# A change to a kernel

A Trainium2 kernel in Tile for eight cores. Each change is traced through the code before it is run; then its result is given, and at the end why.

## The reference

~~~python
import numpy as np
import jax
import jax.numpy as jnp
def _softmax(x, axis=-1):
    return jax.nn.softmax(x, axis=axis)
def _gelu(x):
    return jax.nn.gelu(x, approximate=True)
def _silu(x):
    return jax.nn.silu(x)
def _sigmoid(x):
    return jax.nn.sigmoid(x)
def _layernorm(x, axis=-1, eps=1e-05):
    m = jnp.mean(x, axis=axis, keepdims=True)
    v = jnp.var(x, axis=axis, keepdims=True)
    return (x - m) / jnp.sqrt(v + eps)
def _scatter_add(tgt, idx, src, axis=0):
    return tgt.at[idx].add(src)
def _segment_sum(src, seg, n):
    return jax.ops.segment_sum(src, seg, n)
kernel_name = 'mk_adj_resnorm_d2_adj_r2_957858'
def setup_float32(seed: int=0):
    np.random.seed(seed)
    _w = jnp.asarray
    def _rec_inputs():
        import jax
        import jax.numpy as jnp
        _gk = jax.random.key(0)
        x = -0.000125 + 0.9999 * jax.random.normal(jax.random.fold_in(_gk, 1), (16, 512, 512), jnp.float32)
        _a = jax.random.bernoulli(jax.random.fold_in(_gk, 2), 0.00390625, (16, 512, 512))
        _a = jnp.logical_or(_a, jnp.swapaxes(_a, -1, -2))
        _a = jnp.logical_or(_a, jnp.eye(512, dtype=bool))
        _af = _a.astype(jnp.float32)
        _af = _af * jax.random.uniform(jax.random.fold_in(_gk, 3), (16, 512, 512), jnp.float32, 0.05, 0.999994)
        adj = _af
        return (x, adj)
    x, adj = _rec_inputs()
    def _L0_gnn_setup():
        import jax, jax.numpy as jnp
        import numpy as np
        B, N, H, E = (64, 256, 512, 4)
        BN_EPS = 1e-05
        key = jax.random.key(0)
        ks = jax.random.split(key, 6)
        x = jax.random.normal(ks[0], (B, N, H), dtype=jnp.float32)
        adj = jax.random.uniform(ks[1], (B, N, N), dtype=jnp.float32)
        stdv = 1.0 / np.sqrt(H)
        expert_w = jax.random.uniform(ks[2], (E, H, H), minval=-stdv, maxval=stdv, dtype=jnp.float32)
        r_std = 1.0 / np.sqrt(H)
        router_w = jax.random.uniform(ks[3], (H, E), minval=-r_std, maxval=r_std, dtype=jnp.float32)
        router_b = jax.random.uniform(ks[4], (E,), minval=-r_std, maxval=r_std, dtype=jnp.float32)
        bn_gamma = jnp.ones((E, H), dtype=jnp.float32)
        bn_beta = jnp.zeros((E, H), dtype=jnp.float32)
        return {'x': x, 'adj': adj, 'router_w': router_w, 'router_b': router_b, 'expert_w': expert_w, 'bn_gamma': bn_gamma, 'bn_beta': bn_beta}
    _L0_gnn_all = _L0_gnn_setup()
    _L0_gnn_in = {k: v for k, v in _L0_gnn_all.items() if k in ('router_w', 'router_b', 'expert_w', 'bn_gamma', 'bn_beta')}
    del _L0_gnn_all
    def _L1_gnn_setup():
        import jax, jax.numpy as jnp
        import numpy as np
        NUM_HEADS = 16
        key = jax.random.key(0)
        ks = jax.random.split(key, 7)
        B, N, D = (16, 256, 512)
        return {'x': jax.random.normal(ks[0], (B, N, D), dtype=jnp.float32), 'spatial_encoding': jax.random.normal(ks[1], (B, N, N), dtype=jnp.float32), 'edge_encoding': jax.random.normal(ks[2], (B, N, N), dtype=jnp.float32), 'Wq': jax.random.normal(ks[3], (D, D), dtype=jnp.float32) * D ** (-0.5), 'Wk': jax.random.normal(ks[4], (D, D), dtype=jnp.float32) * D ** (-0.5), 'Wv': jax.random.normal(ks[5], (D, D), dtype=jnp.float32) * D ** (-0.5), 'Wo': jax.random.normal(ks[6], (D, D), dtype=jnp.float32) * D ** (-0.5)}
    _L1_gnn_all = _L1_gnn_setup()
    _L1_gnn_in = {k: v for k, v in _L1_gnn_all.items() if k in ('Wq', 'Wk', 'Wv', 'Wo')}
    del _L1_gnn_all
    return {'x': x, 'adj': adj, 'L0_gnn_router_w': _L0_gnn_in['router_w'], 'L0_gnn_router_b': _L0_gnn_in['router_b'], 'L0_gnn_expert_w': _L0_gnn_in['expert_w'], 'L0_gnn_bn_gamma': _L0_gnn_in['bn_gamma'], 'L0_gnn_bn_beta': _L0_gnn_in['bn_beta'], 'L1_gnn_Wq': _L1_gnn_in['Wq'], 'L1_gnn_Wk': _L1_gnn_in['Wk'], 'L1_gnn_Wv': _L1_gnn_in['Wv'], 'L1_gnn_Wo': _L1_gnn_in['Wo']}
def reference_float32(x, adj, L0_gnn_router_w, L0_gnn_router_b, L0_gnn_expert_w, L0_gnn_bn_gamma, L0_gnn_bn_beta, L1_gnn_Wq, L1_gnn_Wk, L1_gnn_Wv, L1_gnn_Wo):
    import jax
    import jax.numpy as jnp
    def _L0_gnn_ref(x, adj, router_w, router_b, expert_w, bn_gamma, bn_beta):
        import jax, jax.numpy as jnp
        import numpy as np
        B, N, H, E = (64, 256, 512, 4)
        BN_EPS = 1e-05
        scores = x.mean(axis=1) @ router_w + router_b
        top1 = jnp.argmax(scores, axis=-1)
        n_exp = expert_w.shape[0]
        W = expert_w[top1]
        support = jnp.einsum('bnh,bhk->bnk', x, W)
        out = jnp.einsum('bnm,bmk->bnk', adj, support)
        s = jax.ops.segment_sum(out.sum(axis=1), top1, num_segments=n_exp)
        ss = jax.ops.segment_sum((out * out).sum(axis=1), top1, num_segments=n_exp)
        cnt = jax.ops.segment_sum(jnp.ones_like(top1, dtype=out.dtype), top1, num_segments=n_exp) * out.shape[1]
        cnt = jnp.maximum(cnt, 1.0)[:, None]
        mean = s / cnt
        var = ss / cnt - mean * mean
        m = mean[top1][:, None, :]
        inv = jax.lax.rsqrt(var[top1][:, None, :] + BN_EPS)
        y = (out - m) * inv * bn_gamma[top1][:, None, :] + bn_beta[top1][:, None, :]
        return jax.nn.relu(y)
    def _L1_gnn_ref(x, spatial_encoding, edge_encoding, Wq, Wk, Wv, Wo):
        import jax, jax.numpy as jnp
        import numpy as np
        NUM_HEADS = 16
        B, N, D = x.shape
        H = NUM_HEADS
        hd = D // H
        scale = D ** (-0.5)
        def split_heads(t):
            return t.reshape(B, N, H, hd).transpose(0, 2, 1, 3)
        q = split_heads(x @ Wq.T)
        k = split_heads(x @ Wk.T)
        v = split_heads(x @ Wv.T)
        bias = (spatial_encoding + edge_encoding)[:, None]
        a = jnp.einsum('bhnd,bhmd->bhnm', q, k) * scale + bias
        row_nonzero = jnp.any(a != 0, axis=-1, keepdims=True)
        a = jnp.where(row_nonzero, a, -jnp.inf)
        p = jax.nn.softmax(a, axis=-1)
        p = jnp.where(jnp.isnan(p), 0.0, p)
        o = jnp.einsum('bhnm,bhmd->bhnd', p, v)
        o = o.transpose(0, 2, 1, 3).reshape(B, N, D)
        return o @ Wo.T
    x = _layernorm(x + _L0_gnn_ref(x, adj, L0_gnn_router_w, L0_gnn_router_b, L0_gnn_expert_w, L0_gnn_bn_gamma, L0_gnn_bn_beta), axis=-1)
    x = _layernorm(x + _L1_gnn_ref(x, adj, adj, L1_gnn_Wq, L1_gnn_Wk, L1_gnn_Wv, L1_gnn_Wo), axis=-1)
    return x
_drawn_inputs = setup_float32
def setup_float32(seed=0):
    import zlib
    import numpy as np
    out = dict(_drawn_inputs(seed))
    spreads = {'L0_gnn_bn_gamma': (1.0, 0.2), 'L0_gnn_bn_beta': (0.0, 0.1)}
    factors = {'L1_gnn_Wq': 3.478, 'L1_gnn_Wk': 3.484}
    for name, (base, spread) in spreads.items():
        noise = np.random.default_rng([zlib.crc32(name.encode()), seed]).standard_normal(out[name].shape)
        drawn = base * np.exp(spread * noise) if base else spread * noise
        out[name] = jnp.asarray(drawn.astype(out[name].dtype))
    for name, factor in factors.items():
        out[name] = (out[name] * factor).astype(out[name].dtype)
    return out
def setup_inputs():
    return {k: jnp.asarray(v).astype(jnp.bfloat16) for k, v in setup_float32(0).items()}
def reference(**inputs):
    out = reference_float32(**{k: v.astype(jnp.float32) for k, v in inputs.items()})
    return jax.tree.map(lambda v: v.astype(jnp.bfloat16), out)
~~~

## The kernel

This version passes the check below. Parts that the changes do not touch are left out, as marked.

~~~python
import contextlib
from collections import deque
import numpy as np
import concourse.bass as bass
from concourse import mybir
from concourse.kernels.custom_comms.operand import get_peer_info
from concourse.libnrt import ArmIdentity
F32 = mybir.dt.float32
BF16 = mybir.dt.bfloat16
I32 = mybir.dt.int32
AF = mybir.ActivationFunctionType
ALU = mybir.AluOpType
AX = mybir.AxisListType
PE = mybir.EngineType.PE
POOL = mybir.EngineType.Pool
ACT = mybir.EngineType.Activation
DVE = mybir.EngineType.DVE
SP = mybir.EngineType.SP
NB = 2
N = 512
D = 512
T = 4
NE = 4
NH = 16
HD = 32
BN_EPS = 1e-5
LN_EPS = 1e-5
LMID = 10.0
LDEV = 50.0
NG = 2 * T + 3
VMAX = 1e30
ADJ2 = 36.0
QK = 60.0
GROUPS = [list(range(8))]
def input_shard_spec():
    return {
        "x": (("core_a", "core_b", "hbm"), None, None),
        "adj": (("core_a", "core_b", "hbm"), None, None),
    }
def kernel(tc, ins, outs):
# ... lines 41 to 56 left out
    with contextlib.ExitStack() as st:
# ... lines 58 to 65 left out
        def bank(dt=F32):
            return ps[0].tile([128, 512 if dt == F32 else 1024], dt, name="s", tag="s")
        def olbank(dt=F32):
            return po.tile([128, 512 if dt == F32 else 1024], dt, name="ol", tag="ol")
        def fbank():
            return pf.tile([128, 512], F32, name="f", tag="f")
# ... lines 72 to 75 left out
        xn = [wp.tile([128, T, D], BF16, name=f"xn{b}", tag=f"A{b}") for b in range(NB)]
        an = [wp.tile([128, T, N], BF16, name=f"an{b}", tag=f"B{b}") for b in range(NB)]
        identf = cp.tile([128, 128], F32, name="identf")
        self32 = cp.tile([128, 16], F32, name="self32")
        rwb = cp.tile([128, T, NE], BF16, name="rwb")
        rbb = cp.tile([128, NE], BF16, name="rbb")
        gb = cp.tile([32, 128], BF16, name="gb")
        wraw = {}
        def load_w(w):
            wraw[w] = wp.tile([128, T, D], BF16, name=f"raw{w}", tag=f"R{w}")
            nc.sync.dma_start(out=wraw[w][:], in_=ins[f"L1_gnn_{w}"][:, :].rearrange("(t p) h -> p t h", p=128))
        nc.scalar.dma_start(out=identf[:], in_=ident_d[:, :])
        for b in range(NB):
            xv = x[b].rearrange("(t p) d -> p t d", p=128)
            av_ = adj[b].rearrange("(t p) m -> p t m", p=128)
            for dst, src in ((an[b], av_), (xn[b], xv)):
                if b == 0:
                    for i in range(2):
                        nc.sync.dma_start(out=dst[:, 2 * i : 2 * i + 2, :], in_=src[:, 2 * i : 2 * i + 2, :])
                else:
                    nc.sync.dma_start(out=dst[:], in_=src)
        for w in ("Wq", "Wk", "Wv"):
# ... lines 98 to 103 left out
        warm = cp.tile([128, 512], BF16, name="warm")
        nc.vector.memset(warm[:], 0.0)
        def warm_pe(n, mk=fbank, w=None):
            w = mk() if w is None else w
            for _ in range(n):
                nc.tensor.matmul(w[:], lhsT=warm[:, 0:128], rhs=warm[:], start=True, stop=True)
        warm_pe(6)
        ones_f = cp.tile([128, 128], F32, name="ones_f")
        nc.vector.memset(ones_f[:], 1.0)
        ones32 = cp.tile([128, 32], BF16, name="ones32")
        nc.vector.memset(ones32[:], 1.0)
        head32 = cp.tile([128, 32], BF16, name="head32")
# ... lines 116 to 118 left out
        inv_d = cp.tile([128, 1], BF16, name="inv_d")
        nc.vector.memset(inv_d[:], 1.0 / D)
        eps = cp.tile([128, 1], F32, name="eps")
        nc.vector.memset(eps[:], LN_EPS)
        identb = cp.tile([128, 128], BF16, name="identb")
        nc.vector.tensor_copy(identb[:], identf[:])
        rwf = cp.tile([128, T, NE], F32, name="rwf")
        nc.vector.tensor_copy(rwf[:], rwb[:])
        def rsqrt_ln(dst, src):
            nc.scalar.activation(dst, src, AF.Ln, bias=eps[:])
        def rsqrt_exp(dst):
            nc.scalar.activation(dst, dst, AF.Exp, scale=-0.5)
        def rsqrt_eps(dst, src):
            rsqrt_ln(dst, src)
            rsqrt_exp(dst)
        xT = [wp.tile([128, T, N], BF16, name=f"xT{b}", tag=f"X{b}") for b in range(NB)]
        aT = [wp.tile([128, T, N], BF16, name=f"aT{b}", tag=f"D{b}") for b in range(NB)]
        eT = [wp.tile([128, T, N], BF16, name=f"eT{b}") for b in range(NB)]
        oT = [wp.tile([128, T, N], BF16, name=f"oT{b}", tag=f"Z{b}") for b in range(NB)]
        tT = [wp.tile([128, T, N], BF16, name=f"tT{b}", tag=f"F{b}") for b in range(NB)]
        wsel = [wp.tile([128, T, D], BF16, name=f"wsel{b}", tag=f"C{b}") for b in range(NB)]
        ST = cp.tile([128, NB, T, 2], F32, name="ST")
        xs = cp.tile([128, NB, T], F32, name="xs")
        sc = cp.tile([1, NB, NE], F32, name="sc")
        oh1 = cp.tile([1, NB, NE], F32, name="oh1")
        oh = cp.tile([128, NB, NE], F32, name="oh")
        idx = cp.tile([1, NB], I32, name="idx")
        iota = self32[:, 10:14]
        def transpose4(src, outs_, t_outer):
            order = [(t, h) for t in range(T) for h in range(T)] if t_outer else [(t, h) for h in range(T) for t in range(T)]
            for t, h in order:
                nc.tensor.transpose(
                    outs_[h][:, t * 128 : (t + 1) * 128], src[:, t, h * 128 : (h + 1) * 128], identb[:]
                )
        def x_transpose(b):
            tps = [bank(BF16), olbank(BF16), olbank(BF16), bank(BF16)]
            transpose4(xn[b], tps, False)
            for h in range(T):
                nc.scalar.activation(xT[b][:, h, :], tps[h][:, 0:512], AF.Copy, accum_out=xs[:, b, h : h + 1])
        def adj_transpose(b):
            tps = [bank(BF16), olbank(BF16), bank(BF16), olbank(BF16)]
            transpose4(an[b], tps, b == 0)
            for m in range(T):
                if m % 2 and b == 0:
                    nc.scalar.activation(aT[b][:, m, :], tps[m][:, 0:512], AF.Copy)
                else:
                    nc.vector.tensor_copy(aT[b][:, m, :], tps[m][:, 0:512])
        def route(b):
# ... lines 167 to 174 left out
            mx = sp.tile([1, 1], F32, name="mx")
            nc.vector.tensor_reduce(mx[:], sc[:, b, :], axis=AX.X, op=ALU.max)
            pen = sp.tile([1, NE], F32, name="pen")
            nc.vector.tensor_scalar(pen[:], sc[:, b, :], mx[:], 4.0, op0=ALU.is_lt, op1=ALU.mult)
            nc.vector.tensor_tensor(pen[:], pen[:], iota[0:1, :], op=ALU.add)
            mi = sp.tile([1, 1], F32, name="mi")
# ... lines 181 to 189 left out
        def agg(b, hs=range(T), extra_dve=None):
            for h in hs:
                tps = bank()
                for m in range(T):
                    nc.tensor.matmul(
                        tps[:], lhsT=xn[b][:, m, h * 128 : (h + 1) * 128], rhs=aT[b][:, m, :],
                        start=m == 0, stop=m == T - 1,
                    )
                nc.vector.tensor_copy(tT[b][:, h, :], tps[:])
                if extra_dve:
                    extra_dve(h)
        def expert(b, extra_act=None, extra_dve=None):
            for k in range(T):
# ... lines 203 to 208 left out
                bs = sp.tile([128, 6], F32, name="bs")
# ... lines 210 to 216 left out
        rsw = {w: cp.tile([128, T], F32, name=f"rs{w}") for w in ("Wq", "Wk", "Wv")}
        def row_mean(w, t):
            junk = sp.tile([128, D], BF16, name="junk")
            nc.scalar.activation(junk[:], wraw[w][:, t, :], AF.Copy, scale=1.0 / D, accum_out=rsw[w][:, t : t + 1])
        def center(w, t, eng=nc.vector):
            eng.tensor_scalar(wraw[w][:, t, :], wraw[w][:, t, :], rsw[w][:, t : t + 1], None, op0=ALU.subtract)
        goodp = cp.tile([128, NG], F32, name="goodp")
        lacc = cp.tile([128, 256], F32, name="lacc")
        nc.gpsimd.memset(lacc[:], 0.0)
        aq = [wp.tile([128, 7, 1, N], BF16, name=f"aq{b}", tag=["G3", "G2"][b]) for b in range(NB)]
        def adj_square(b):
            for m in range(T):
                nc.gpsimd.tensor_tensor(aq[b][:, m, 0, :], aT[b][:, m, :], aT[b][:, m, :], op=ALU.mult)
        def adj_guard_mm():
            f = bank()
            for b in range(NB):
                for m in range(T):
                    for t in range(T):
                        nc.tensor.matmul(
                            f[:, b * T + t : b * T + t + 1], lhsT=aq[b][:, m, 0, t * 128 : (t + 1) * 128],
                            rhs=ones32[:, 0:1], start=b == 0 and m == 0 and t == 0,
                            stop=b == NB - 1 and m == T - 1 and t == T - 1,
                        )
            return f
        def adj_guard(f):
            arow = cp.tile([128, 2 * T], F32, name="arow")
            nc.vector.tensor_copy(arow[:], f[:, 0 : 2 * T])
            nc.vector.tensor_scalar(goodp[:, 0 : 2 * T], arow[:], ADJ2, None, op0=ALU.is_le)
            nc.vector.scalar_tensor_tensor(
                goodp[:, 0 : 2 * T], arow[:], 0.0, goodp[:, 0 : 2 * T], op0=ALU.is_gt, op1=ALU.mult
            )
        def exp_adj(b):
            for h in range(2):
                nc.scalar.activation(eT[b][:, 2 * h : 2 * h + 2], aT[b][:, 2 * h : 2 * h + 2], AF.Exp, scale=2.0)
# ... lines 251 to 261 left out
        for t in range(T):
            row_mean("Wq", t)
        agg(1, range(0, 2), extra_dve=lambda h: center("Wq", h))
        route(1)
        exp_adj(1)
        agg(1, range(2, 4), extra_dve=lambda h: center("Wq", h))
        for t in range(T):
            row_mean("Wk", t)
        gbT = cp.tile([128, 2, NE, T], F32, name="gbT")
        gsel = cp.tile([128, 2, NB, T], F32, name="gsel")
# ... lines 272 to 276 left out
        ohs = cp.tile([16, NE], F32, name="ohs")
        nc.vector.tensor_scalar(ohs[:], oh[0:16, 0, :], self32[0:16, 8:9], None, op0=ALU.mult)
        nc.vector.scalar_tensor_tensor(ohs[:], oh[0:16, 1, :], self32[0:16, 9:10], ohs[:], op0=ALU.mult, op1=ALU.add)
        oha = cp.tile([128, NE], F32, name="oha")
        with tc.collective(replica_groups=GROUPS, shared_outs=[oha[:]], sems=1) as cc:
            (recv,) = cc.sems
            inc = cc.remote_dma_broadcast_einops(oha[:], ohs[:], remote_sem=recv, repeat="R p f -> S (R p) f")
            cc.wait_inc(recv, inc, acquire=[oha[:]])
        def row_mean_v(k):
            row_mean("Wv", k)
            center("Wv", k, nc.gpsimd)
        expert(0, extra_act=row_mean_v, extra_dve=lambda k: center("Wk", k, nc.gpsimd if k == 3 else nc.vector))
        gps = olbank(BF16)
        nc.tensor.transpose(gps[:, 0:32], gb[:], identb[0:32, 0:32])
        gtmp = [cp.tile([128, 2, T, NE], F32, name=f"gtmp{b}") for b in range(NB)]
        match = cp.tile([128, NB], F32, name="match")
        mtmp = cp.tile([128, NB, NE], F32, name="mtmp")
        cnt = cp.tile([128, NB], F32, name="cnt")
        rcnt = cp.tile([128, NB], F32, name="rcnt")
        selm = cp.tile([128, NB, 8], F32, name="selm")
        def gsel_mul(b):
            nc.vector.tensor_tensor(
                gtmp[b][:], gbT[:].rearrange("p a e t -> p a t e"),
                oh[:, b, :].unsqueeze(1).unsqueeze(1).to_broadcast([128, 2, T, NE]), op=ALU.mult,
            )
        def gsel_sum(b):
            nc.vector.tensor_reduce(gsel[:, :, b, :], gtmp[b][:], axis=AX.X, op=ALU.add)
        def route_jobs(k):
            if k == 0:
                nc.vector.tensor_copy(gbT[:], gps[:, 0:32].rearrange("p (a e t) -> p a e t", a=2, e=NE))
                nc.vector.tensor_tensor(
                    mtmp[:], oh[:], oha[:].unsqueeze(1).to_broadcast([128, NB, NE]), op=ALU.mult
                )
            elif k == 1:
                gsel_mul(0)
                nc.vector.tensor_reduce(match[:], mtmp[:], axis=AX.X, op=ALU.add)
            elif k == 2:
                gsel_mul(1)
                gsel_sum(0)
        def count_jobs():
            cps = olbank()
            nc.tensor.matmul(cps[:, 0:NB], lhsT=ones_f[:], rhs=match[:], start=True, stop=True)
            yield lambda: nc.vector.tensor_scalar(cnt[:], cps[:, 0:NB], 0.125, 1.0 / N, op0=ALU.mult, op1=ALU.max)
            yield lambda: gsel_sum(1)
            yield lambda: nc.vector.reciprocal(rcnt[:], cnt[:])
            yield lambda: nc.vector.tensor_tensor(match[:], match[:], rcnt[:], op=ALU.mult)
            yield lambda: nc.vector.tensor_tensor(
                selm[:], match[:].unsqueeze(2).to_broadcast([128, NB, 8]),
                self32[:, 0:8].unsqueeze(1).to_broadcast([128, NB, 8]), op=ALU.mult,
            )
        expert(1, extra_dve=route_jobs)
        wT = {w: wp.tile([128, T, D], BF16, name=f"wT{w}") for w in ("Wq", "Wk", "Wv", "Wo")}
        def transpose_w(w, act=(1, 3), tiles=range(T), after=lambda: None, late=False):
            evacs = []
            for h in tiles:
# ... lines 332 to 334 left out
                if h in act:
                    evacs.append(lambda h=h, tp=tp: nc.scalar.activation(wT[w][:, h, :], tp[:, 0:512], AF.Copy))
                else:
                    evacs.append(lambda h=h, tp=tp: nc.vector.tensor_copy(wT[w][:, h, :], tp[:, 0:512]))
                if not late:
                    evacs.pop()()
                after()
            return lambda: [evac() for evac in evacs]
        transpose_w("Wo", act=range(T))
        sq = cp.tile([128, NB, T], F32, name="sq")
# ... lines 345 to 348 left out
        stm = cp.tile([16, 128], F32, name="stm")
        nc.vector.tensor_copy(stm[:], sps[0:16, 0:128])
        sta = cp.tile([128, 128], F32, name="sta")
        with tc.collective(replica_groups=GROUPS, shared_outs=[sta[:]], sems=1) as cc:
            (recv,) = cc.sems
            inc = cc.remote_dma_broadcast_einops(sta[:], stm[:], remote_sem=recv, repeat="R p f -> S (R p) f")
            cc.wait_inc(recv, inc, acquire=[sta[:]])
        jobs = deque(count_jobs())
        def next_job():
            if jobs:
                jobs.popleft()()
# ... lines 360 to 366 left out
        m2 = cp.tile([128, NB, T], F32, name="m2")
        mean = cp.tile([128, NB, T], F32, name="mean")
# ... lines 369 to 371 left out
        av = cp.tile([128, NB, T], F32, name="av")
        bv = cp.tile([128, NB, T], F32, name="bv")
        rs = cp.tile([128, NB, T], F32, name="rs")
        rsqrt_eps(rs[:], m2[:])
        nc.vector.tensor_tensor(bv[:], mean[:], gsel[:, 0], op=ALU.mult)
        transpose_w("Wv", act=(), tiles=range(2))
# ... lines 378 to 388 left out
        G = []
        ob = [wp.tile([128, T, D], BF16, name=f"ob{b}", tag=["RWv", "RWo"][b]) for b in range(NB)]
        oTn = [wp.tile([128, T, N], BF16, name=f"oTn{b}", tag=["RWq", "RWk"][b]) for b in range(NB)]
        zT = [wp.tile([128, T, N], BF16, name=f"zT{b}", tag=f"F{b}") for b in range(NB)]
        zs = [wp.tile([128, T, N], BF16, name=f"zs{b}", tag=f"C{b}") for b in range(NB)]
        qT = [wp.tile([128, T, N], BF16, name=f"qT{b}", tag=f"A{b}") for b in range(NB)]
        kT = [wp.tile([128, T, N], BF16, name=f"kT{b}", tag=f"B{b}") for b in range(NB)]
        V = [wp.tile([128, T, D], BF16, name=f"V{b}", tag=f"D{b}") for b in range(NB)]
        rstd = [cp.tile([128, T], F32, name=f"rstd{b}") for b in range(NB)]
        zq = {}
        ys = {}
        def y_tile(b, k):
            y = ys[b, k] = sp.tile([128, N], BF16, name="y", bufs=4)
            nc.scalar.activation(y[:], oT[b][:, k, :], AF.Relu, scale=av[:, b, k : k + 1], bias=bv[:, b, k : k + 1])
        for b in range(NB):
            zq[b] = wp.tile([128, 7, 1, N], BF16, name=f"zq{b}", tag=["G2", "G4"][b])[:, 0:T, 0]
        def y_tile2(b, k, eng):
            y = ys[b, k] = sp.tile([128, N], BF16, name="y", bufs=4)
            eng.tensor_scalar(
                y[:], oT[b][:, k, :], av[:, b, k : k + 1], bv[:, b, k : k + 1], op0=ALU.mult, op1=ALU.add
            )
            eng.tensor_scalar_max(y[:], y[:], 0.0)
        def z_tile(b, k, eng, eng2):
            eng.tensor_tensor(zT[b][:, k, :], ys.pop((b, k))[:], xT[b][:, k, :], op=ALU.add)
            if eng2 is not None:
                eng2.tensor_tensor(zq[b][:, k, :], zT[b][:, k, :], zT[b][:, k, :], op=ALU.mult)
        def stats_mm(b, f, ks=range(T), first=True, last=True):
            for k in ks:
                for t in range(T):
                    for i, src in enumerate((zT[b], zq[b])):
                        nc.tensor.matmul(
                            f[:, 2 * t + i : 2 * t + i + 1], lhsT=src[:, k, t * 128 : (t + 1) * 128],
                            rhs=inv_d[:], start=first and k == ks[0] and t == 0 and i == 0,
                            stop=last and k == ks[-1] and t == T - 1 and i == 1,
                        )
        mzs, vzs = {}, {}
        mhalf = cp.tile([128, T], F32, name="mhalf")
        nc.gpsimd.memset(mhalf[:], -0.5)
        def stats_dve(b, f):
            mz = f[:, 0 : 2 * T].rearrange("p (t i) -> p t i", i=2)
            mc = mzs[b] = cp.tile([128, T], F32, name=f"mz{b}")
            nc.vector.tensor_copy(mc[:], mz[:, :, 0])
            vz = vzs[b] = cp.tile([128, T], F32, name=f"vz{b}")
            nc.vector.tensor_tensor(vz[:], mz[:, :, 0], mc[:], op=ALU.mult)
            nc.vector.tensor_tensor(vz[:], mz[:, :, 1], vz[:], op=ALU.subtract)
        rbc = [wp.tile([128, N], F32, name=f"rbc{b}")[:] for b in range(NB)]
        ksq = wp.tile([128, T, N], BF16, name="ksq", tag="F0")
        qsq = wp.tile([128, T, N], BF16, name="qsq", tag="X0")
        qk_max = cp.tile([128, 2], F32, name="qk_max")
        def qk_square(d, w):
            src, dst = (qT, qsq) if w == "Wq" else (kT, ksq)
            nc.gpsimd.tensor_tensor(dst[:, d, :], src[1][:, d, :], src[1][:, d, :], op=ALU.mult)
        def qk_norms(w, f):
            src = qsq if w == "Wq" else ksq
            if w == "Wq":
                warm_pe(2, w=f)
            for d in range(T):
                nc.tensor.matmul(f[32 * d : 32 * d + 32, :], lhsT=head32[:], rhs=src[:, d, :], start=True, stop=True)
        def qk_norm_max(w, f):
            i = int(w == "Wq")
            nc.vector.tensor_reduce(qk_max[:, i : i + 1], f[:], axis=AX.X, op=ALU.max)
        def bcast_mm(b, f, ts=range(T)):
            for t in ts:
                nc.tensor.transpose(
                    f[:, t * 128 : (t + 1) * 128], rstd[b][:, t : t + 1].to_broadcast([128, 128]), identf[:]
                )
        def bcast_post(b, f):
            nc.vector.tensor_copy(rbc[b], f[:])
        def zscale(b):
            for k in range(T):
                nc.gpsimd.tensor_tensor(zs[b][:, k, :], zT[b][:, k, :], rbc[b], op=ALU.mult)
        def qk_mm(b, d, w, f):
            for h in range(T):
                nc.tensor.matmul(
                    f[:], lhsT=wT[w][:, h, d * 128 : (d + 1) * 128], rhs=zT[b][:, h, :], start=h == 0, stop=h == T - 1
                )
        def qk_post(b, d, w, f, rb=None, n=slice(0, N)):
            dst = qT if w == "Wq" else kT
            nc.vector.tensor_tensor(dst[b][:, d, n], f[:, n], (rbc[b] if rb is None else rb)[:, n], op=ALU.mult)
        def v_mm(b, t, f, hs=range(T)):
            for h in hs:
                nc.tensor.matmul(
                    f[:], lhsT=zT[b][:, h, t * 128 : (t + 1) * 128], rhs=wT["Wv"][:, h, :], start=h == 0, stop=h == T - 1
                )
        def v_post(b, t, f):
            nc.vector.tensor_scalar(V[b][:, t, :], f[:], rstd[b][:, t : t + 1], None, op0=ALU.mult)
        def wo_mm(b, t, f, ds=range(T), first=True, last=True):
            for d in ds:
                nc.tensor.matmul(
                    f[:], lhsT=oTn[b][:, d, t * 128 : (t + 1) * 128], rhs=wT["Wo"][:, d, :],
                    start=first and d == ds[0], stop=False if not last else d == ds[-1],
                )
        def res_mm(b, t, f):
            for k in range(T):
                nc.tensor.matmul(
                    f[:, k * 128 : (k + 1) * 128], lhsT=zs[b][:, k, t * 128 : (t + 1) * 128], rhs=identb[:],
                    start=k == 0, stop=False,
                )
        lnv = {}
        mvs = cp.tile([128, NB * T, 3], F32, name="mvs")
        def ln_copy(b, t, f):
            z2 = sp.tile([128, D], BF16, name="z2", bufs=4)
            lnv[b, t] = z2, mvs[:, b * T + t]
            nc.vector.tensor_copy(z2[:], f[:])
        def ln_stats(b, t, src=None):
            z2, mvt = lnv[b, t]
            bs = sp.tile([128, 6], F32, name="lbs")
            nc.vector.bn_stats(bs[:], z2[:])
            nc.vector.bn_aggr(mvt[:, 0:2], bs[:])
        def ln_act(b, t):
            mvt = lnv[b, t][1]
            rsqrt_eps(mvt[:, 2:3], mvt[:, 1:2])
        def ln_out(b, t, eng, cols=slice(0, D), pop=True):
            z2, mvt = lnv.pop((b, t)) if pop else lnv[b, t]
            eng.tensor_scalar(
                ob[b][:, t, cols], z2[:, cols], mvt[:, 0:1], mvt[:, 2:3], op0=ALU.subtract, op1=ALU.mult
            )
        outv = out[:, :, :].rearrange("(r b) (t p) c -> b p r t c", b=NB, p=128)
        def root_wait(arm, which, cc, recv):
            base = arm.logical - arm.logical % 8
            total = 0
            for s in range(1, 8):
                total += get_peer_info(pa_of[base + s], pa_of[base]).peer_dma_mask.bit_count()
            cc.wait_inc(recv, total * len(which), acquire=[G[i][:] for i in which])
        def send(i, cc, recv, wait=False):
            g = G[i]
            b, t0, nt, cols = chunks[i]
            for arm in tc.SwitchCoreId([POOL], n=128):
                r = arm.logical % 8
                root = pa_of[arm.logical - r]
                if r == 0:
                    cc.wait_entry_barrier(synchronizes=[g[:]])
                    if wait:
                        root_wait(arm, [i], cc, recv)
                else:
                    info = get_peer_info(arm.pa, root)
                    dst, src = g[:, r - 1], ob[b][:, t0 : t0 + nt, cols]
                    if nt > 1:
                        dst, src = dst.rearrange("p t c -> p (t c)"), src.rearrange("p t c -> p (t c)")
                    else:
                        dst, src = dst[:, 0], src[:, 0]
                    cc.remote_dma(
                        dst, src, remote_sem=recv, pid=info.peer_pid, routing_id=info.peer_routing_id,
                        dma_engine_mask=info.peer_dma_mask,
                    )
            nc.sync.dma_start(
                out=outv[b, :, 0, t0 : t0 + nt, cols], in_=ob[b][:, t0 : t0 + nt, cols], cond=pid == 0
            )
        def receive(which, cc, recv):
            for arm in tc.SwitchCoreId([POOL], n=128):
                if arm.logical % 8 == 0:
                    root_wait(arm, which, cc, recv)
            store(which)
        def store(which):
            for i in which:
                b, t0, nt, cols = chunks[i]
                for t in range(nt):
                    nc.sync.dma_start(out=outv[b, :, 1:8, t0 + t, cols], in_=G[i][:, :, t], cond=pid == 0)
        plan, early, dve_jobs, act_jobs, rx_jobs = {}, {}, {}, {}, {}
        def run_pe(g):
            if g not in plan:
                warm_pe(2)
            for mm, post, mk in plan.pop(g, []):
                f = mk()
                mm(f)
                early.setdefault(g, []).append(lambda post=post, f=f: post(f, g))
        def run(jobs, g):
            for fn in jobs.pop(g, []):
                fn()
        def unit(g, mm, post, mk=fbank):
            plan.setdefault(g, []).append((mm, post, mk))
        def qk_unit(g, b, d, w, mk=fbank):
            unit(g, lambda f: qk_mm(b, d, w, f), lambda f, g: qk_post(b, d, w, f), mk)
        def v_unit(g, b, t, mk=fbank):
            unit(g, lambda f: v_mm(b, t, f), lambda f, g: v_post(b, t, f), mk)
        def act_rsqrt(g, dst, src):
            act_jobs.setdefault((g, 0), []).append(lambda: rsqrt_ln(dst, src))
            act_jobs.setdefault((g, 1), []).append(lambda: rsqrt_exp(dst))
        def wo_unit(g, b, t):
            def mm(f):
                res_mm(b, t, f)
                wo_mm(b, t, f, first=False)
            def post(f, g):
                ln_copy(b, t, f)
                done = g + 2
                if g == 30:
                    done = g + 1
                    ln_stats(b, t)
                else:
                    dve_jobs.setdefault(g, []).append(lambda: ln_stats(b, t))
                mvt = lnv[b, t][1]
                if b:
                    act_rsqrt(done, mvt[:, 2:3], mvt[:, 1:2])
                elif t % 2:
                    pair = mvs[:, t - 1 : t + 1]
                    act_rsqrt(g + 2, pair[:, :, 2:3], pair[:, :, 1:2])
                else:
                    return
                def finish():
                    if b == 0:
                        ln_out(b, t - 1, nc.vector)
                    ln_out(b, t, nc.vector)
                    cc = opened[0]
                    for i, (cb, t0, nt, _) in enumerate(chunks):
                        if (cb, t0 + nt - 1) == (b, t):
                            send(i, cc, cc.sems[i], wait=i == 0)
                            if i == 0:
                                rx_jobs.setdefault(g + 5, []).append(lambda: store([0]))
                                continue
                            rx_jobs.setdefault({23: 27, 26: 30}.get(g, len(groups) + (g == 30)), []).append(lambda i=i: receive([i], cc, cc.sems[i]))
                dve_jobs.setdefault(done, []).append(finish)
            unit(g, mm, post)
        groups = []
        for q in range(T):
            for n0 in (0, 256):
                for m0 in (0, 2):
                    groups.append((0, n0, 256, q, range(m0, m0 + 2)))
        for n0, nw in ((0, 256), (256, 128), (384, 128)):
            for q in range(T):
                for m0 in range(0, T, 512 // nw):
                    groups.append((1, n0, nw, q, range(m0, m0 + 512 // nw)))
        pool_steps = range(18, 30)
        pool_steps2 = (20, 22, 24, 26)
        p2s, ols = {}, {}
        def scores(g):
            b, n0, nw, q, ms = groups[g]
            pair = ps[1].tile([128, 2, 512], F32, name="s2")
            tiles = [pair[:, 0], pair[:, 1], bank()[:], bank()[:]]
            for i, m in enumerate(ms):
                for j in range(4):
                    nc.tensor.matmul(
                        tiles[j][:, i * nw : (i + 1) * nw],
                        lhsT=kT[b][32 * j : 32 * j + 32, q, m * 128 : (m + 1) * 128],
                        rhs=qT[b][32 * j : 32 * j + 32, q, n0 : n0 + nw],
                        start=True, stop=True,
                    )
            return pair[:], tiles[2], tiles[3]
        def probs(g, tiles):
            b, n0, nw, q, ms = groups[g]
            nm = len(ms)
            p = pp.tile([128, 4, nm, nw], BF16, name="p", bufs=2)
            p2 = pp.tile([128, 4, nm, nw], BF16, name="p2", bufs=4)
            for e, j in enumerate((1, 2, 3)):
                if e:
                    dst, src = p[:, j], tiles[e].rearrange("p (a n) -> p a n", a=nm)
                else:
                    dst, src = p[:, 0:2].rearrange("p h a n -> p h (a n)"), tiles[0]
                nc.scalar.activation(dst, src, AF.Exp, scale=float(D) ** -0.5)
                if j % 2:
                    shared = g in (pool_steps if j == 3 else pool_steps2)
                    step = nm // 2 if shared else 2
                    for i in range(0, nm, step):
                        (nc.gpsimd if shared and i else nc.vector).tensor_tensor(
                            p2[:, j - 1 : j + 1, i : i + step], p[:, j - 1 : j + 1, i : i + step],
                            eT[b][:, ms[0] + i : ms[0] + i + step, n0 : n0 + nw]
                            .unsqueeze(1).to_broadcast([128, 2, step, nw]),
                            op=ALU.mult,
                        )
                run(act_jobs, (g, e))
                if j == 1:
                    run(early, g)
            p2s[g] = p2
        def pv(g):
            b, n0, nw, q, ms = groups[g]
            if ms[0] == 0:
                ols[b, n0, q] = olbank()
            ol = ols[b, n0, q]
            p2 = p2s.pop(g)
            for i, m in enumerate(ms):
                for j in range(4):
                    h = 4 * q + j
                    nc.tensor.matmul(
                        ol[32 * j : 32 * j + 32, 0:nw], lhsT=V[b][:, m, h * 32 : h * 32 + 32], rhs=p2[:, j, i, :],
                        start=m == 0, stop=False,
                    )
                for j in range(4):
                    nc.tensor.matmul(
                        ol[32 * j : 32 * j + 32, nw : 2 * nw], lhsT=ones32[:], rhs=p2[:, j, i, :],
                        start=False, stop=m == T - 1,
                    )
        def ends_block(g):
            return 0 <= g and groups[g][4][-1] == T - 1
        lns = {}
        def norm_ln(g):
            b, n0, nw, q, ms = groups[g]
            ol = ols[b, n0, q]
            ln = sp.tile([128, nw], F32, name="ln", bufs=4)[:]
            lns[g] = ln, sp.tile([128, nw], F32, name="lr", bufs=3)
            nc.scalar.activation(ln, ol[:, nw : 2 * nw], AF.Ln, scale=float(np.exp(-LMID)))
        def norm_exp(g):
            ln, lr = lns[g]
            nc.scalar.activation(lr[:], ln, AF.Exp, scale=-1.0)
        def norm_mul(g):
            b, n0, nw, q, ms = groups[g]
            ol = ols.pop((b, n0, q))
            ln, lr = lns.pop(g)
            nc.vector.scalar_tensor_tensor(
                oTn[b][:, q, n0 : n0 + nw], ol[:, 0:nw], float(np.exp(-LMID)), lr[:], op0=ALU.mult, op1=ALU.mult
            )
            if b == 0:
                nc.gpsimd.tensor_tensor(lacc[:, 0:nw], lacc[:, 0:nw], lr[:], op=ALU.add)
        flag = cp.tile([1, NG], F32, name="flag")
        flags = cp.tile([1, 8, NG], F32, name="flags")
        nbad = cp.tile([1, 1], I32, name="nbad")
        lmx = cp.tile([128, 3], F32, name="lmx")
        def flag_check():
            nc.vector.tensor_tensor(lmx[:, 1:2], qk_max[:, 0:1], qk_max[:, 1:2], op=ALU.mult)
            nc.vector.tensor_reduce(lmx[:, 2:3], mvs[:, 0:T, 1], axis=AX.X, op=ALU.add)
            for i, bound in ((0, np.exp(LDEV)), (1, QK**2 * D), (2, VMAX)):
                nc.vector.tensor_scalar(
                    goodp[:, NG - 3 + i : NG - 2 + i], lmx[:, i : i + 1], float(bound), None, op0=ALU.is_le
                )
        def flag_mm(f):
            warm_pe(3, w=f)
            nc.tensor.matmul(f[0:1, 0 : NG], lhsT=ones_f[:, 0:1], rhs=goodp[:], start=True, stop=True)
        def flag_post(f):
            nc.vector.tensor_copy(flag[:], f[0:1, 0 : NG])
            flag_inc.append(flag_bcast(opened[0]))
        flag_inc = []
        def flag_bcast(cc):
            return cc.remote_dma_broadcast_einops(
                flags[:], flag[:], remote_sem=cc.sems[len(G)], repeat="R p f -> S p R f"
            )
        def flag_recv(cc, inc):
            cc.wait_inc(cc.sems[len(G)], inc, acquire=[flags[:]])
            total = sp.tile([1, 1], F32, name="total")
            nc.vector.tensor_reduce(total[:], flags[:].rearrange("p r f -> p (r f)"), axis=AX.X, op=ALU.add)
            nc.vector.tensor_scalar(nbad[:], total[:], -1.0, 8.0 * 128 * (NG), op0=ALU.mult, op1=ALU.add)
        def slow_path():
            scale = float(D) ** -0.5
            for b in range(NB):
                ad = wp.tile([128, T, N], BF16, name=f"ad{b}", tag=f"eT{b}")
                nc.sync.dma_start(out=ad[:], in_=adj[b].rearrange("(t p) m -> p t m", p=128))
                for t in range(T):
                    rows = slice(t * 128, (t + 1) * 128)
                    for q in range(T):
                        ol = olbank()
                        for j in range(4):
                            h = 4 * q + j
                            sps_ = bank()
                            nc.tensor.matmul(
                                sps_[:], lhsT=qT[b][32 * j : 32 * j + 32, q, rows], rhs=kT[b][32 * j : 32 * j + 32, q, :],
                                start=True, stop=True,
                            )
                            a = sp.tile([128, N], F32, name="slow_a", bufs=1)
                            nc.vector.scalar_tensor_tensor(
                                a[:], sps_[:], 0.5 * scale, ad[:, t, :], op0=ALU.mult, op1=ALU.add
                            )
                            mm = sp.tile([128, 4], F32, name="slow_m")
                            nc.vector.tensor_reduce(mm[:, 0:1], a[:], axis=AX.X, op=ALU.max)
                            nc.vector.tensor_reduce(mm[:, 1:2], a[:], axis=AX.X, op=ALU.min)
                            nc.vector.tensor_scalar(mm[:, 2:3], mm[:, 0:1], 0.0, None, op0=ALU.is_gt)
                            nc.vector.scalar_tensor_tensor(
                                mm[:, 2:3], mm[:, 1:2], 0.0, mm[:, 2:3], op0=ALU.is_lt, op1=ALU.max
                            )
                            nc.vector.tensor_scalar(mm[:, 1:2], mm[:, 0:1], -2.0, None, op0=ALU.mult)
                            nc.scalar.activation(a[:], a[:], AF.Exp, scale=2.0, bias=mm[:, 1:2], accum_out=mm[:, 3:4])
                            nc.vector.reciprocal(mm[:, 3:4], mm[:, 3:4])
                            nc.vector.tensor_tensor(mm[:, 3:4], mm[:, 3:4], mm[:, 2:3], op=ALU.mult)
                            pn = sp.tile([128, N], BF16, name="slow_p", tag="y", bufs=4)
                            nc.vector.tensor_scalar(pn[:], a[:], mm[:, 3:4], None, op0=ALU.mult)
                            pt = bank(BF16)
                            for m in range(T):
                                nc.tensor.transpose(
                                    pt[:, m * 128 : (m + 1) * 128], pn[:, m * 128 : (m + 1) * 128], identb[:]
                                )
                            pT = sp.tile([128, N], BF16, name="slow_pT", tag="junk")
                            nc.scalar.activation(pT[:], pt[:, 0:512], AF.Copy)
                            for m in range(T):
                                nc.tensor.matmul(
                                    ol[32 * j : 32 * j + 32, 0:128], lhsT=V[b][:, m, h * 32 : h * 32 + 32],
                                    rhs=pT[:, m * 128 : (m + 1) * 128], start=m == 0, stop=m == T - 1,
                                )
                        nc.vector.tensor_copy(oTn[b][:, q, rows], ol[:, 0:128])
                for t in range(T):
                    f = fbank()
# ... lines 765 to 769 left out
                    ln_out(b, t, nc.vector)
            with tc.collective(replica_groups=GROUPS, shared_outs=[g[:] for g in G], sems=1) as cc:
                for i in range(len(G)):
                    send(i, cc, cc.sems[0])
                receive(range(len(G)), cc, cc.sems[0])
        col = contextlib.ExitStack()
        opened = []
# ... lines 777 to 780 left out
        def kq0_mm(k):
            for w, dst in (("Wk", fk), ("Wq", fq)):
                nc.tensor.matmul(dst[:], lhsT=wT[w][:, k, 0:128], rhs=zT[0][:, k, :], start=k == 3, stop=k == 2)
# ... lines 784 to 800 left out
        stats_dve(0, f)
        rsqrt_eps(rstd[0][:], vzs[0][:])
        y_tile(1, 2)
        fv0 = bank()
# ... lines 805 to 824 left out
        qk_post(0, 1, "Wk", fk1)
        early[0] = [lambda: qk_post(0, 0, "Wq", fq, n=hi)]
        y_tile2(1, 3, nc.gpsimd)
        for k in range(T):
            z_tile(1, k, nc.gpsimd, nc.gpsimd)
        zscale(0)
        def stats_post(f, g):
            stats_dve(1, f)
            nc.gpsimd.tensor_scalar(rstd[1][:], vzs[1][:], LN_EPS, None, op0=ALU.add)
            nc.gpsimd.tensor_tensor(rstd[1][:], rstd[1][:], mhalf[:], op=ALU.pow)
# ... lines 835 to 839 left out
        qk_unit(5, 0, 2, "Wq")
        unit(6, lambda f: stats_mm(1, f), stats_post, bank)
        qk_unit(6, 0, 3, "Wk")
        unit(8, lambda f: bcast_mm(1, f), lambda f, g: bcast_post(1, f), bank)
        qk_unit(8, 0, 3, "Wq")
        dve_jobs[9] = [lambda: zscale(1)]
        for g, t in ((7, 0), (9, 1), (17, 2), (18, 3)):
            v_unit(g, 1, t)
        for i, g in enumerate((*range(10, 17), 19)):
            d, w = i // 2, ("Wk", "Wq")[i % 2]
            qk_unit(g, 1, d, w)
            dve_jobs.setdefault(g, []).append(lambda d=d, w=w: qk_square(d, w))
        for g, w in ((24, "Wk"), (25, "Wq")):
            unit(g, lambda f, w=w: qk_norms(w, f), lambda f, g, w=w: qk_norm_max(w, f))
        dve_jobs.setdefault(19, []).append(
            lambda: nc.vector.tensor_reduce(lmx[:, 0:1], lacc[:], axis=AX.X, op=ALU.max)
        )
        early[27] = [flag_check]
        unit(28, flag_mm, lambda f, g: flag_post(f))
        for g, b, t in ((20, 0, 0), (21, 0, 1), (22, 0, 2), (23, 0, 3), (26, 1, 0), (27, 1, 1), (30, 1, 2)):
            wo_unit(g, b, t)
        pv_steps = {g: (g - 3,) if g > 2 else () for g in range(24)}
        pv_steps[24] = (21, 22)
        last = len(groups) - 1
        for g in range(last + 1):
            if g == 10:
                for i, (_, _, nt, cols) in enumerate(chunks):
                    G.append(wp.tile([128, 7, nt, cols.stop - cols.start], BF16, name=f"G{i}"))
                cc = col.enter_context(
                    tc.collective(
                        replica_groups=GROUPS, shared_outs=[*(g_[:] for g_ in G), flags[:]], sems=len(G) + 1,
                        alternate_barrier_sems=True,
                    )
                )
                opened.append(cc)
            tiles = scores(g) if g else s0
            ended = None
            for i in pv_steps.get(g, (g - 2,) if g >= 2 else ()):
                pv(i)
                if ends_block(i):
                    ended = i
                    act_jobs.setdefault((g, 1), []).append(lambda: norm_ln(ended))
                    act_jobs.setdefault((g, 2), []).append(lambda: norm_exp(ended))
            run_pe(g)
            probs(g, tiles)
            if ended is not None:
                norm_mul(ended)
            run(dve_jobs, g)
            run(rx_jobs, g)
        pv(last - 1)
        norm_ln(last - 1)
        norm_exp(last - 1)
        run(act_jobs, (last + 1, 0))
        run(act_jobs, (last + 1, 1))
        norm_mul(last - 1)
        run(rx_jobs, last + 1)
        run(dve_jobs, last + 1)
        tail = bank()
        res_mm(1, 3, tail)
# ... lines 899 to 907 left out
        ln_act(1, 3)
        run(rx_jobs, last + 2)
        assert not plan and not early and not act_jobs and not dve_jobs and not rx_jobs
        for i in (5, 6):
            ln_out(1, 3, nc.vector, chunks[i][3], pop=False)
            send(i, cc, cc.sems[i])
        flag_recv(cc, flag_inc[0])
        for i in (5, 6):
            receive([i], cc, cc.sems[i])
        col.close()
        ms.close()
# ... lines 919 to 922 left out
~~~

## The check

Each version is built for the chip and then run in the instruction-level simulator with its race detector on. The run must end, and the outputs must be finite and agree with the reference within bounds. A version can fail by a data race, a semaphore race, a deadlock, NaN or inf, wrong values, a read of memory that it has not written, or a refusal by the build. The simulator fills memory that was never written with NaN and refuses most reads of bytes that still belong to an earlier tile. Tile gives a tile its slot at its first write; tiles of one tag take their slots in the order in which the code first writes them, while other ready work may be reordered; a deadlock over slots is found when the kernel is built.

## Change 1, to the kernel above

~~~diff
--- before.py
+++ after.py
@@ -577,7 +577,9 @@
                 else:
                     dve_jobs.setdefault(g, []).append(lambda: ln_stats(b, t))
                 mvt = lnv[b, t][1]
-                if b:
+                if g == 30:
+                    act_jobs[done, 0] = [lambda: rsqrt_eps(mvt[:, 2:3], mvt[:, 1:2])]
+                elif b:
                     act_rsqrt(done, mvt[:, 2:3], mvt[:, 1:2])
                 elif t % 2:
                     pair = mvs[:, t - 1 : t + 1]
@@ -595,8 +597,8 @@
                             if i == 0:
                                 rx_jobs.setdefault(g + 5, []).append(lambda: store([0]))
                                 continue
-                            rx_jobs.setdefault({23: 27, 26: 30}.get(g, len(groups) + (g == 30)), []).append(lambda i=i: receive([i], cc, cc.sems[i]))
-                dve_jobs.setdefault(done, []).append(finish)
+                            rx_jobs.setdefault({23: 27, 26: 30, 27: 30}.get(g, len(groups)), []).append(lambda i=i: receive([i], cc, cc.sems[i]))
+                (early if g == 30 else dve_jobs).setdefault(done, []).append(finish)
             unit(g, mm, post)
         groups = []
         for q in range(T):
~~~

### Trace

1. The diff, hunk by hunk.
 - Hunk 1, in `wo_unit.post`: for g == 30 (b=1, t=2), `act_jobs[done, 0]` is assigned one lambda doing Ln and Exp on `mvs[:, 6, 1:2]` -> `mvs[:, 6, 2:3]`. It replaces `act_rsqrt`, which split the two over (31,0) and (31,1).
 - Hunk 2a: the receive of the chunk ending at g=27 moves from rx step 32 to 30; the chunk ending at g=30 moves from 33 to 32. This touches `cc.sems[i]`, `G[i]` and the output stores.
 - Hunk 2b: `finish` for g=30 goes into `early[31]` instead of `dve_jobs[31]`. It touches `z2`, `ob[1][:, 2]` and the Pool send.

2. Group numbering. Batch 0 gives 4·2·2 = 16 groups (0..15). Batch 1 gives 8 (16..23) for nw=256, then 4 (24..27) and 4 (28..31). So `len(groups)` is 32 and `last` is 31. At g=30, `done` = 31.

3. Does the plain assignment to `act_jobs[31, 0]` drop a job? Keys (x,0) come from `act_rsqrt`: for batch 0 pairs at 21+2=23 and 23+2=25, for batch 1 at 28 and 29. Norm jobs use (g,1) and (g,2). Nothing printed uses (31,0) otherwise, and at step 31 the norm jobs append to (31,1) and (31,2) by `setdefault`. No job is lost.

4. Does `finish` now read the reciprocal deviation before it is written? In `probs(31)`, the first trip has e=0, j=1. It issues the Exp, the p2 multiply, then `run(act_jobs, (g, e))`, and only then `if j == 1: run(early, g)`. So Ln and Exp into `mvt[:, 2:3]` precede `ln_out(1, 2)` in program order. `mvt[:, 0:2]` was written by `ln_stats(b, t)` called directly in post at step 30. Tile then orders ScalarE's write before VectorE's read. `rsqrt_eps` is Ln, then in-place Exp with scale -0.5, on the same column; its bias `eps` is [128,1]. The operands are those of the old calls, and the value is the same.

5. Is `early[31]` drained, and is it mutated while iterated? Post runs inside `run(early, 30)`, which popped key 30; it adds key 31. At step 31, `run_pe` finds no plan, so only `warm_pe(2)` runs; `probs(31)` pops `early[31]`. The assertion on empty tables sees it gone.

6. Are the receive keys still in the future when inserted? The g=27 finish runs in `dve_jobs[29]`, adding `rx_jobs[30]`, which runs at the end of step 30. The g=26 finish runs at 28 and also adds to 30, ahead of it. The g=30 finish runs in `probs(31)`, adding key 32, which `run(rx_jobs, last + 1)` drains after the loop. Key 33 is now empty and `pop(g, [])` tolerates that. `chunks` is left out; the g=27 and g=30 keys hold for whichever chunk ends there.

7. Can the earlier Pool waits deadlock? The root at step 30 waits on Pool for peers' chunk sends, issued by peers at step 29. A peer's path to that send needs its own compute and the collective entered at step 10. Flags are broadcast at step 28 and waited for only in `flag_recv`, after every such send. Root Pool work after step 30: `pool_steps` ends at 29, the `lacc` add is batch 0 only, so only sends and receives remain. For the last moved chunk, peers send at step 31 and the root waits at step 32; sends of chunks 5 and 6 come later on all cores. On the main path no peer wait depends on the root passing a receive. Up to the receives of chunks 5 and 6, SP stores behind the receive hold only later output stores, which feed no compute.

8. Semaphores: each chunk has its own `cc.sems[i]`, and the wait total over seven peers is unchanged. The root's `wait_entry_barrier(synchronizes=[g[:]])` in send still precedes its `root_wait` with `acquire` on the same `G[i]`, before `store`. Moving whole calls leaves this pairing intact.

9. Could the Pool switch inside `probs(31)` trap a slot? The step-31 p and p2 multiplies use VectorE only, since 31 is outside both pool ranges. `ln_out` on VectorE waits for the Ln/Exp, which follow only the first Exp of step 31; that Exp needs scores already issued by TensorE. `z2` has four slots; the (0,3) slot is released at step 25. No cycle forms.

10. Output ranges: stores of the moved chunks write distinct rows through `outv[b, :, 1:8, ...]`, and `ob[1][:, 2]` is written once on this path before its send. No new overlap appears. Lines 899 to 907 are left out and are not guessed at.

11. Weighing: no fault found. The riskiest new access is `ln_out(1, 2)` in `early[31]` reading `mvt[:, 2:3]`; it is closed by `run(act_jobs, (g, e))` standing before `run(early, g)` in `probs`. The forecast is a pass.

Verdict before the run: it passes the check (chance of passing: 92 in 100).

### Result

The version passed the check.

## Why change 1 passed

A near version gave wrong values:

~~~text
AssertionError: relative error 2.918742e-01 > 2e-2
assert 0.2918741838162904 < 0.02
~~~

From that version to this one:

~~~diff
--- before.py
+++ after.py
@@ -578,5 +578,7 @@
                     dve_jobs.setdefault(g, []).append(lambda: ln_stats(b, t))
                 mvt = lnv[b, t][1]
-                if b:
+                if g == 30:
+                    act_jobs[done, 0] = [lambda: rsqrt_eps(mvt[:, 2:3], mvt[:, 1:2])]
+                elif b:
                     act_rsqrt(done, mvt[:, 2:3], mvt[:, 1:2])
                 elif t % 2:
~~~

The change runs `finish` for g = 30 from `early[31]`, and that is where it could break. In `probs(31)` the first trip is e = 0, j = 1: `run(act_jobs, (g, e))` comes first, then `run(early, g)`, and the keys (31, 1) and (31, 2) run only in later trips. `ln_out(1, 2)` reads `mvt[:, 2:3]`, so both halves of the reciprocal deviation must be issued by (31, 0) at the latest. The added `act_jobs[done, 0] = [lambda: rsqrt_eps(...)]` does that: Ln and Exp both precede the read in program order, and Tile orders VectorE's read behind ScalarE's write.

The near version kept `act_rsqrt(done, ...)`, which files `rsqrt_ln` under (31, 0) and `rsqrt_exp` under (31, 1). `finish` then ran between the two. Tile tracks dependencies in the order the code issues, so `ln_out` waited for the Ln, and the Exp waited for `ln_out`. Nothing raced: the rows of b = 1, t = 2 were scaled by ln(var + eps) instead of the inverse square root of var + eps. That is finite and properly ordered, so the check reports only wrong values: a relative error of 0.29 against 2e-2. The deciding rule comes from the code's issue order and from Tile's program-order dependencies.

On a chip. No chip run of this version is shown, and a pass in the simulator leaves that open.

The trace in hindsight. Step 4 decided it: it traced (31, 0) ahead of `early[31]` and found Ln and Exp both there; the near run confirms that this is the fragile place.

Step 7 is false in "The root at step 30 waits on Pool for peers' chunk sends", and again in "the root waits at step 32". `root_wait` calls `cc.wait_inc` without `block_collective`, which executes nothing and holds no engine; later accesses to the acquired `G[i]`, here the stores on the sync queue, wait for the count. The absence of a cycle stands all the same.

The recounted groups (32), `done` values and count of `z2` slots are right. The pass settles step 6's moved keys for this check. Step 6 left the bounds of `chunks` open because those lines are left out.

To carry over. When a consumer is moved earlier inside a step whose producer is split over several job keys, check that every part of the producer is issued before it: Tile faithfully orders a read after a half-finished in-place value, and the result is wrong values, not a race.
